# A change to a kernel

A Trainium2 kernel in raw Bass. Each change is traced through the code before it is run; then its result is given, and at the end why.

## The inputs

The reference program's inputs, by name, type and shape:

~~~text
x: float32 [1250, 1024]
src: int32 [40000]
dst: int32 [40000]
L0_gnn_W1: float32 [1024, 1024]
L0_gnn_b1: float32 [1024]
L0_gnn_gamma: float32 [1024]
L0_gnn_beta: float32 [1024]
L0_gnn_W2: float32 [1024, 1024]
L0_gnn_b2: float32 [1024]
L0_mix_Wq: float32 [1024, 1024]
L0_mix_Wk: float32 [1024, 1024]
L0_mix_Wv: float32 [1024, 1024]
L0_mix_proj: float32 [64, 256]
L0_mix_Wo: float32 [1024, 1024]
L0_mix_bo: float32 [1024]
L0_ffn_Wr: float32 [8, 1024]
L0_ffn_W1: float32 [8, 512, 1024]
L0_ffn_W2: float32 [8, 1024, 256]
~~~

## The kernel

This version passes the check below. Parts that the changes do not touch are left out, as marked.

~~~python
from contextlib import ExitStack
import numpy as np
import concourse.bass as bass
from concourse import mybir
F32 = mybir.dt.float32
F32R = mybir.dt.float32r
# ... lines 7 to 12 stand in the diff
N, D = 1250, 1024
T = 125
NT = N // T
KD = D // 128
CW = 418
NP = 3 * CW
# ... lines 19 to 22 left out
NG = NCH // GC
HEADS, DH, FEAT = 16, 64, 256
PAIRS = HEADS // 2
EXP, FF = 8, 256
BN_EPS, LN_EPS, ATT_EPS = 1e-5, 1e-5, 1e-8
COMBOS = ((0, 0), (0, 1), (1, 0))
def slab_steps():
    s = [("H", 1, f) for f in range(KD)] + [("H", 2, f) for f in range(KD)]
    s += [("V", 0), ("K", 0), ("Q", 0)]
# ... lines 32 to 39 stand in the diff
def steps():
    o = [("LNA",)]
    for b in range(NT):
        o.append(("G", b))
# ... lines 44 to 51 left out
    def with_split(key):
        n = SLAB[key] + 1
        return ([("P", n)] if n < len(SLABS) else []) + [key]
# ... lines 55 to 70 left out
    for p in range(PAIRS):
        more = p + 1 < PAIRS
# ... lines 73 to 82 left out
    for f in range(KD):
        o += with_split(("O", f))
        if f:
            o.append(("OT", f - 1))
    o += [("OT", KD - 1), ("LN2",), ("FL", 0)]
    for j in range(NT):
# ... lines 89 to 120 stand in the diff
        small = lambda name, shape, dt=F32: ctx.enter_context(nc.sbuf_tensor(name, shape, dt))
        ident = small("ident", [128, 128])
        onesf = small("onesf", [128, 128])
        zeros = small("zeros", [128, 128], BF16)
# ... lines 125 to 138 left out
        nw = small("nw", [128, 6 * NT])
# ... lines 140 to 143 left out
        rstd = small("rstd", [T, NT])
        bst = small("bst", [128, 3 * 6])
        bmv = small("bmv", [128, 2])
        bsc = small("bsc", [128, 2])
# ... lines 148 to 153 stand in the diff
        BIG = 2 * KD * NP * 4
        big = [at("big_hi", 0, [128, KD, NP], F32R), at("big_lo", BIG // 2, [128, KD, NP], F32R)]
        slab_raw = [at(f"slab_raw{s}", BIG + 4096 * s, [128, KD * 128]) for s in range(2)]
        slab_p = [[at(f"slab_{'hl'[q]}{s}", BIG + 8192 + 8192 * s + 4096 * q, [128, KD, 128], F32R)
                   for q in range(2)] for s in range(2)]
        R = BIG + 24576
# ... lines 160 to 201 left out
        acc = at("acc", R, [T, NT, D])
        gnn_in = [at(f"gnn_in{s}", R + 40960 + 5024 * s, [128, NP]) for s in range(2)]
        otmp = [at(f"otmp{s}", R + 51008 + 5024 * s, [128, NP]) for s in range(2)]
# ... lines 205 to 234 stand in the diff
        oh_ready = [sem(f"oh_ready{j}") for j in range(GC)]
        oh_used = [sem(f"oh_used{j}") for j in range(GC)]
        diag_added = sem("diag_added")
# ... lines 238 to 263 left out
        gnn_landed = [sem(f"gnn_landed{s}") for s in range(2)]
        xr_landed = [sem(f"xr_landed{s}") for s in range(2)]
        ln2_var = sem("ln2_var")
# ... lines 267 to 275 stand in the diff
        dve_done = sem("dve_done")
        wr_zeroed = sem("wr_zeroed")
        wr_hi = sem("wr_hi")
# ... lines 279 to 281 left out
        def chunks(ap):
            return ap.rearrange("p (q c) -> p q c", c=CW)
        def cols(ps, rows_=128):
            return ps[:rows_, :].rearrange("p (q c) -> p q c", c=512)[:, :, :CW]
        def blocks(ps, n, w, rows_):
            return ps[:rows_, :n * 128].rearrange("p (j c) -> p j c", c=128)[:, :, :w]
# ... lines 288 to 293 left out
        def _(sp):
            sp.dma_start(dsti[:, :], dst_cols).then_inc(edges_in, 16)
            sp.dma_start(srci[:, :], src_cols).then_inc(edges_in, 16)
            sp.dma_start(grp_i[:, :], dst_groups).then_inc(edges_in, 16)
# ... lines 298 to 314 left out
            for k in ORDER:
# ... lines 316 to 320 left out
                elif k[0] == "LNB":
                    i = k[1]
                    sp.wait_ge(act_done, ACTED[k])
# ... lines 324 to 328 left out
                    sp.dma_start(xs_d[0].rearrange("f p (j c) -> j p f c", c=128)[i],
                                 x0t[i % 2][:, :].rearrange("p (f c) -> p f c", c=128)
                                 ).then_inc(x0_stored[i % 2], 16)
# ... lines 332 to 337 stand in the diff
                        load_xs(2, 0)
                        load_xs(2, 1)
                    if t + 2 < KD:
                        sp.wait_ge(dve_done, DVED[k])
                        load_xs(layer, t + 2)
                elif k[0] == "P":
                    n = k[1]
                    if n + 2 < len(SLABS):
                        sp.wait_ge(dve_done, DVED[k])
                        sp.dma_start(slab_raw[n % 2][:, :], slabs[n + 2]).then_inc(slab_landed[n % 2], 16)
                elif k[0] == "HT":
                    sp.wait_ge(act_done, ACTED[k])
                    sp.dma_start(xs_d[1][k[1]], hout[:, :]).then_inc(h_stored, 16)
                elif k[0] == "H" and k[1] == 2:
                    f = k[2]
                    sp.wait_ge(act_done, ACTED[k])
# ... lines 354 to 382 left out
                elif k[0] == "AP":
                    if k[1] + 2 < KD:
                        sp.wait_ge(dve_done, DVED[k])
                        sp.dma_start(at_in[k[1] % 2][:, :], at_d[k[1] + 2]).then_inc(at_landed[k[1] % 2], 16)
                elif k[0] == "O":
                    f = k[1]
                    if f + 2 < KD:
                        sp.wait_ge(dve_done, DVED[k])
                        sp.dma_start(gnn_in[f % 2][:, :], gnn_d[f + 2]).then_inc(gnn_landed[f % 2], 16)
                elif k[0] == "OT":
                    f = k[1]
                    if f + 2 < KD:
                        sp.wait_ge(dve_done, DVED[k])
                        sp.dma_start(x_in[f % 2][:, :, :],
                                     x.rearrange("(j p) (f c) -> f p j c", p=T, c=128)[f + 2]
# ... lines 398 to 416 stand in the diff
            pool.memset(onesf[:, :], 1.0).then_inc(memset_done, 1)
            pool.memset(eps[:, :], LN_EPS).then_inc(memset_done, 1)
            pool.memset(adj[:, :, N:NP].bitcast(F32), 0.0).then_inc(memset_done, 1)
            pool.memset(dinv_b[:, N:NP], 0.0).then_inc(memset_done, 1)
# ... lines 421 to 425 left out
            for k in ORDER:
                if k[0] == "G":
# ... lines 428 to 430 left out
                    pool.wait_ge(act_done, ACTED[k])
                    blk = cnt[b % 2][:, T * b:T * b + T]
                    pool.tensor_tensor(blk, blk, ident[:T, :T], ALU.add).then_inc(diag_added, 1)
                elif k[0] == "MP":
                    pool.wait_ge(dve_done, DVED[("XT", 0)])
# ... lines 436 to 440 left out
                elif k[0] == "LNB":
                    i = k[1]
                    pool.wait_ge(act_done, ACTED[k])
                    pool.wait_ge(pe_landed[i % 2], 16 * (i // 2 + 1))
                    if i >= 2:
# ... lines 446 to 451 stand in the diff
            def link(ins):
                links[0] += 1
                ins.then_inc(achain, 1)
                act.wait_ge(achain, links[0])
            def done(k, ins, free=True):
                ins.then_inc(act_done, 1)
            copy = lambda o, i, **kw: act.activation(o, i, ACT.Copy, **kw)
            for k in ORDER:
# ... lines 460 to 462 left out
                if kind in PSUM_KINDS:
                    u, s = FULL[k], slot_of(k)
                    ps = slot[s]
                    if kind not in ("Z", "VA"):
                        act.wait_ge(psum_full, u)
                if kind == "LNA":
                    for i in range(NT):
# ... lines 470 to 473 left out
                        ins = act.activation(xt[i % 2][:, :], dx[:, i, :], ACT.Square, accum_out=vsum[:, i:i + 1])
# ... lines 475 to 567 left out
                elif kind == "QP":
                    act.activation(chunks(qp_p[0][:, k[3], :]), cols(ps), ACT.Relu).then_inc(act_done, 1)
                elif kind == "AT":
# ... lines 571 to 574 left out
                    if p and h == 0:
                        act.wait_ge(dve_done, DVED[("RC", p - 1)])
                    o, a, b = 64 * h, 64 * h, 64 - 64 * h
                    copy(chunks(num[o:o + 64, :]), cols(ps)[a:a + 64])
                    ins = copy(chunks(nrm[o:o + 64, :]), cols(ps)[b:b + 64], bias=ATT_EPS)
                    ins.then_inc(act_done, 1)
                elif kind == "AP":
                    t = k[1]
                    act.wait_ge(at_landed[t % 2], 16 * (t // 2 + 1))
                    copy(big[0][:, t, :], at_in[t % 2][:, :]).then_inc(act_done, 1)
# ... lines 585 to 587 left out
                elif kind == "R":
                    copy(chunks(lgt[:, :]), cols(ps, 2 * EXP)).then_inc(act_done, 1)
                elif kind == "RT":
# ... lines 591 to 613 stand in the diff
            def link(ins):
                links[0] += 1
                ins.then_inc(chain, 1)
                dve.wait_ge(chain, links[0])
            def tt(o, a, b, op):
                return dve.tensor_tensor(o, a, b, op)
            def ts(o, a, s1, op0, s2=None, op1=None):
                return dve.tensor_scalar(o, a, s1, s2, op0, op1) if op1 is not None else \
                    dve.tensor_scalar(o, a, s1, None, op0)
# ... lines 623 to 661 left out
            for k in ORDER:
# ... lines 663 to 794 left out
                elif kind == "OT":
                    f = k[1]
                    dve.wait_ge(psum_full, u)
# ... lines 798 to 800 left out
                elif kind == "LN2":
                    dve.wait_ge(dve_done, DVED[("OT", KD - 1)])
# ... lines 803 to 806 left out
                    ts(nw[:T, 0:NT], l2mv[:, 1:2 * NT:2], LN_EPS, ALU.add).then_inc(ln2_var, 1)
                    dve.wait_ge(ln2_std, 1)
                    dve.wait_ge(ln2_var, 1)
                    link(newton(rstd[:, :], nw[:T, 0:NT], std[:T, :], NT, T, nw[:, NT:3 * NT]))
                elif kind == "FL":
# ... lines 812 to 817 stand in the diff
                    dve.wait_ge(act_done, ACTED[k])
                    dve.wait_ge(const_in, 16 * 4)
                    l_, rk, rt = lg[:, :, :], rank[:, :, :], rtmp[:, :, :]
                    two = lg2[:, :].rearrange("p (j e) -> p j e", e=2 * EXP)
# ... lines 822 to 832 left out
                    m1, m2, df, ex, w1, w2_ = (rsm[:, NT * i:NT * i + NT] for i in range(6))
# ... lines 834 to 837 left out
                    tt(df, m2, m1, ALU.subtract).then_inc(exp_in, 1)
                    dve.wait_ge(exp_out, 1)
                    link(ts(w2_, ex, 1.0, ALU.add))
                    link(dve.reciprocal(w1, w2_))
                    link(tt(w2_, ex, w1, ALU.mult))
# ... lines 843 to 874 stand in the diff
                u = FULL[k] - 1
                if u >= 2:
                    before = UNITS[u - 2]
# ... lines 878 to 885 stand in the diff
                        ten.wait_ge(act_done, ACTED[before])
            def slab_product(k, ps):
                n = SLAB[k]
                ten.wait_ge(dve_done, DVED[("P", n)])
                w = slab_p[n % 2]
                for kt in range(KD):
                    if k[0] == "O" and k[1] == 0:
                        ten.wait_ge(dve_done, DVED[("AP", kt)])
                    for c, (a, b) in enumerate(COMBOS):
                        for q in range(3):
                            mm = ten.matmul(ps[:, 512 * q:512 * q + CW], w[a][:, kt, :],
# ... lines 897 to 900 left out
            for k in ORDER:
# ... lines 902 to 907 left out
                if kind == "G":
# ... lines 909 to 924 left out
                    for to, at_, w in span:
                        mm = ten.matmul(ps[:T, to:to + w], zeros[:T, :T], iota_t[:, at_:at_ + w],
                                        start=False, stop=True, skip_group_check=True)
                    start = end
                elif kind == "GT":
                    b = k[1]
                    ten.wait_ge(diag_added, b + 1)
                    for j in range(NT):
                        mm = ten.transpose(ps[:T, 128 * j:128 * j + T], cnt[b % 2][:, T * j:T * j + T],
                                           ident[:T, :T])
                elif kind == "DB":
                    ten.wait_ge(diag_ready, 1)
                    for j in range(NT):
                        mm = ten.matmul(ps[:, 128 * j:128 * j + T], onesf[:T, :], diag[:, j, :],
                                        start=True, stop=True)
                elif kind == "Z":
                    _, layer, t = k
                    ten.wait_ge(dve_done, DVED[("ZP", layer, t)])
                    for j in range(NT):
                        for a in range(2):
                            for q in range(3):
# ... lines 946 to 960 stand in the diff
                        src_t = htmp[k[1] % 2]
                        ten.wait_ge(act_done, ACTED[("H", 1, k[1])])
                    elif kind == "VT":
                        src_t = vt
                        ten.wait_ge(act_done, ACTED[("V", k[1])])
                    else:
                        src_t = otmp[k[1] % 2]
                        ten.wait_ge(dve_done, DVED[("O", k[1])])
                    for j in range(NT):
                        mm = ten.transpose(ps[:T, 128 * j:128 * j + 128], src_t[:, T * j:T * j + T], ident[:, :])
                elif kind in ("XT", "FT"):
# ... lines 972 to 975 left out
                    else:
                        src_t = flat[i % 2]
                        ten.wait_ge(dve_done, DVED[("FL", i)])
                    for j in range(KD):
                        mm = ten.transpose(ps[:, 128 * j:128 * j + T], src_t[:, 128 * j:128 * j + 128],
# ... lines 981 to 1017 left out
                elif kind == "AT":
                    p, h = k[1], k[2]
                    ten.wait_ge(dve_done, DVED[("S", p)])
                    ten.wait_ge(dve_done, DVED[("QP", p, h, 1)])
                    for f in range(2):
                        for c, (a, b) in enumerate(COMBOS):
                            for q in range(3):
                                mm = ten.matmul(ps[:, 512 * q:512 * q + CW], s_p[a][:, h, f, :],
                                                qp_p[b][:, f, CW * q:CW * q + CW],
                                                start=(f == 0 and c == 0), stop=(f == 1 and c == 2))
                elif kind == "R":
                    ten.wait_ge(dve_done, DVED[("FT", NT - 1)])
                    for kt in range(KD):
                        for a in range(2):
                            for q in range(3):
                                mm = ten.matmul(ps[:, 512 * q:512 * q + CW],
                                                wr_p[a][:, 2 * EXP * kt:2 * EXP * kt + 128],
                                                big[a][:, kt, CW * q:CW * q + CW],
                                                start=(kt == 0 and a == 0), stop=(kt == KD - 1 and a == 1))
                elif kind == "RT":
                    ten.wait_ge(act_done, ACTED[("R",)])
# ... lines 1039 to 1058 stand in the diff
    ang = (pos * div).astype(np.float32)
    return np.stack([np.sin(ang), np.cos(ang)], axis=-1).reshape(N, D).astype(np.float32)
def kernel(x, src, dst, L0_gnn_W1, L0_gnn_b1, L0_gnn_gamma, L0_gnn_beta, L0_gnn_W2, L0_gnn_b2,
# ... lines 1062 to 1065 left out
    def columns(w):
        return np.asarray(w).reshape(KD, 128, KD, 128).transpose(2, 1, 0, 3).reshape(KD, 128, D)
    by_name = {("H", 1): columns(L0_gnn_W1), ("H", 2): columns(L0_gnn_W2), "V": columns(L0_mix_Wv),
# ... lines 1069 to 1077 stand in the diff
    arrays = {
        "x": f(x),
        "src_cols": f(src).reshape(NCH, CH).T, "dst_cols": f(dst).reshape(NCH, CH).T,
# ... lines 1081 to 1088 left out
        "group_no": np.concatenate([
            np.stack([np.arange(NG) + 1, NG - np.arange(NG)], axis=1),
            np.tile(np.arange(NT) * T, (NG, 1)), np.tile(np.arange(NT) * T + T, (NG, 1))], axis=1
        ).astype(np.float32),
# ... lines 1093 to 1104 stand in the diff
~~~

## The check

Each version is built for the chip and then run in the instruction-level simulator with its race detector on. The run must end, and the outputs must be finite and agree with the reference within bounds. A version can fail by a data race, a semaphore race, a deadlock, NaN or inf, wrong values, a read of memory that it has not written, or a refusal by the build. The simulator fills memory that was never written with NaN and refuses most reads of bytes that still belong to an earlier tile. The race detector takes semaphore waits and drains, with what follows from them, as order. Queue order serves between TensorE's matmuls and transposes, except in the row-tile case below; on another engine it does not order a compute instruction's write after an earlier compute instruction's read, whatever the distance. It also counts as data races, when nothing orders them, two engines on one PSUM bank and 32-partition quadrant, reads included; two matmuls from different row tiles of one tiling mode into one bank and quadrant; and two Pool instructions in which different Q7 cores both read or both write the same 16 partitions, the cores being counted from each operand's start partition. A wait on an engine's compute instruction covers its earlier compute instructions. Most reads of SBUF or PSUM bytes last written under another tensor's name are refused, padding included.

## Change 1, to the kernel above

~~~diff
--- before.py
+++ after.py
@@ -7,6 +7,7 @@
 BF16 = mybir.dt.bfloat16
 F16 = mybir.dt.float16
 I32 = mybir.dt.int32
+U32 = mybir.dt.uint32
 ALU = mybir.AluOpType
 ACT = mybir.ActivationFunctionType
 AX = mybir.AxisListType
@@ -32,8 +33,6 @@
     for p in range(1, PAIRS):
         s += [("K", p), ("Q", p), ("V", p)]
     s += [("O", f) for f in range(KD)]
-    for e in range(EXP):
-        s += [("GA", e, 0), ("VA", e, 0), ("GA", e, 1), ("VA", e, 1)]
     return s
 SLABS = slab_steps()
 SLAB = {k: n for n, k in enumerate(SLABS)}
@@ -89,32 +88,51 @@
         if j + 1 < NT:
             o.append(("FL", j + 1))
         o.append(("FT", j))
-    o += [("R",), ("RT",), ("W2P", 0)]
-    for e in range(EXP):
-        o += with_split(("GA", e, 0))
-        if e:
-            o += [("OUT", e - 1, j) for j in range(NT)] + [("W2P", e)]
-        for key in (("VA", e, 0), ("GA", e, 1), ("VA", e, 1)):
-            o += with_split(key)
-    o += [("OUT", EXP - 1, j) for j in range(NT)]
+    o += [("R",), ("RT",), ("PX",)]
     return o
 ORDER = steps()
 PSUM_KINDS = {"G", "GT", "DB", "Z", "H", "HT", "XT", "V", "VT", "K", "Q", "KK", "QP", "AT",
-              "O", "OT", "FT", "R", "RT", "S", "GA", "VA", "OUT"}
-ACT_KINDS = PSUM_KINDS - {"O", "OT", "OUT"} | {"P", "ZP", "KC", "AP", "W2P", "LNB", "MP"}
+              "O", "OT", "FT", "R", "RT", "PX", "S"}
+ACT_KINDS = PSUM_KINDS - {"O", "OT", "PX"} | {"P", "ZP", "KC", "AP", "LNB", "MP"}
 DVE_KINDS = {"ZP", "Z", "P", "XT", "VT", "K", "Q", "KK", "S", "QP", "RC", "AP", "O", "OT",
-             "FL", "FT", "RT", "W2P", "MP", "VA", "OUT"}
-def numbered(kinds):
-    return {k: n + 1 for n, k in enumerate(k for k in ORDER if k[0] in kinds)}
+             "FL", "FT", "RT", "PX", "MP"}
+def numbered(kinds, order=ORDER):
+    return {k: n + 1 for n, k in enumerate(k for k in order if k[0] in kinds)}
 FULL = numbered(PSUM_KINDS)
 ACTED = numbered(ACT_KINDS)
 DVED = numbered(DVE_KINDS)
 def slot_of(key):
     return (FULL[key] - 1) % 2
-def freed(key):
-    return (FULL[key] - 1) // 2 + 1
-def build(nc, x, src_cols, dst_cols, dst_groups, slabs, w2, wr, proj, feat_rows, consts, group_no, tie,
-          iota, pe, out):
+RT_ = 105
+NRT = 4
+CAP = NRT * RT_
+ROUNDS = -(-N // CAP)
+HALVES = FF // 128
+WS = 2 * HALVES
+NWS = EXP * WS
+def round_steps():
+    o = [("WP", 0), ("WP", 1), ("LS", 0), ("LS", 1), ("W2P", 0)] + [("XE", 0, i) for i in range(NRT)]
+    for e in range(EXP):
+        for n, key in enumerate((("GA", e, 0), ("VA", e, 0), ("GA", e, 1), ("VA", e, 1))):
+            m = WS * e + n + 2
+            o += [("WP", m)] if m < NWS else []
+            o.append(key)
+            if e + 1 < EXP and n >= 2:
+                o.append(("XE", e + 1, n - 2))
+        if e + 1 < EXP:
+            o += [("XE", e + 1, i) for i in range(2, NRT)] + [("W2P", e + 1)]
+        o += [("LS", e + 2)] if e + 2 < EXP else []
+        o += [("OUT", e, i) for i in range(NRT)]
+    return o
+ROUND = round_steps()
+WIDE = numbered({"XE", "OUT"}, ROUND)
+NARROW = numbered({"GA", "VA"}, ROUND)
+R_FULL = numbered({"XE", "OUT", "GA", "VA", "LS"}, ROUND)
+R_ACT = numbered({"WP", "W2P", "XE", "GA", "VA", "OUT"}, ROUND)
+R_DVE = numbered({"WP", "W2P", "XE", "VA", "LS"}, ROUND)
+WIDE_KEYS, NARROW_KEYS = list(WIDE), list(NARROW)
+def build(nc, x, src_cols, dst_cols, dst_groups, slabs, w1, w2, wr, proj, feat_rows, consts, group_no, tie,
+          iota, pe, blank, before, places, tokens, out):
     ctx = ExitStack()
     with ctx:
         sem = lambda name: ctx.enter_context(nc.semaphore(name))
@@ -148,6 +166,12 @@
         l2st = small("l2st", [T, 2 * 6])
         l2mv = small("l2mv", [T, 2 * NT])
         rw = small("rw", [T, NT * EXP])
+        place_no = small("place_no", [RT_, NRT])
+        token = [small(f"token{s}", [RT_, NRT], U32) for s in range(3)]
+        share = [small(f"share{s}", [RT_, NRT]) for s in range(3)]
+        ls_a = small("ls_a", [RT_, NRT])
+        ls_b = small("ls_b", [RT_, NRT])
+        rounds_n = small("rounds_n", [1, 1], I32)
         base = (nc.sbuf_base + 31) // 32 * 32
         def at(name, off, shape, dt=F32):
             return nc.alloc_sbuf_tensor_at(name, shape, dt, offset=base + off)
@@ -205,30 +229,51 @@
         x_in = [at(f"x_in{s}", R + 61056 + 5120 * s, [T, NT, 128]) for s in range(2)]
         at_in = [at(f"at_in{s}", R + 71296 + 5024 * s, [128, NP]) for s in range(2)]
         flat = [at(f"flat{s}", R + 40960 + 4096 * s, [T, D]) for s in range(2)]
-        a_p = [at(f"a_{'hl'[q]}", R + 40960 + 10048 * q, [128, 2, NP], F32R) for q in range(2)]
-        sil = at("sil", R + 61056, [128, NP])
-        actt = at("actt", R + 66080, [128, NP])
-        w2_raw = at("w2_raw", R + 71104, [128, 2, D])
-        w2_p = [at(f"w2_{'hl'[q]}", R + 79296 + 8192 * q, [128, 2, D], F32R) for q in range(2)]
         lg = at("lg", R + 61056, [T, NT, EXP])
-        lgt = at("lgt", R + 40960, [2 * EXP, NP])
-        lg2 = at("lg2", R + 45984, [T, NT * 2 * EXP])
+        lgt = at("lgt", R + 71680, [2 * EXP, NP])
+        lg2 = at("lg2", R + 76800, [T, NT * 2 * EXP])
         cmp_gt = at("cmp_gt", R + 61376, [T, NT, EXP * EXP])
         cmp_ge = at("cmp_ge", R + 66080, [T, NT, EXP * EXP])
         tie_t = at("tie_t", R + 95680, [T, EXP * EXP])
         rank = at("rank", R + 95936, [T, NT, EXP])
         rsm = at("rsm", R + 96256, [T, 8 * NT])
         rtmp = at("rtmp", R + 96576, [T, NT, EXP])
+        xe_p = [[at(f"xe_{'hl'[q]}{s}", 26880 * s + 13440 * q, [128, KD, CAP], F32R) for q in range(2)]
+                for s in range(2)]
+        ws_p = [[at(f"ws_{'hl'[q]}{s}", 53760 + 8192 * s + 4096 * q, [128, KD, 128], F32R)
+                 for q in range(2)] for s in range(3)]
+        pos = at("pos", 78336, [T, NT * EXP])
+        rec = at("rec", 78656, [T, NT, EXP, 6], BF16)
+        ws_raw = [at(f"ws_raw{s}", BIG + 4096 * s, [128, KD * 128]) for s in range(4)]
+        w2_raw = at("w2_raw", BIG + 16384, [128, 2, D])
+        xg = [at(f"xg{s}", R + 16384 * s, [RT_, NRT, D]) for s in range(2)]
+        y = [at(f"y{i}", R + 32768 + 4096 * i, [RT_, D]) for i in range(NRT)]
+        w2_p = [[at(f"w2_{'hl'[q]}{s}", R + 49152 + 16384 * s + 8192 * q, [128, 2, D], F32R)
+                 for q in range(2)] for s in range(2)]
+        a_p = [at(f"a_{'hl'[q]}", R + 81920 + 3360 * q, [128, 2, CAP], F32R) for q in range(2)]
+        sil = at("sil", R + 88640, [128, CAP])
+        actt = at("actt", R + 90336, [128, CAP])
+        hit = at("hit", R + 92032, [T, NT, CAP], BF16)
+        place_iota = at("place_iota", R + 100448, [T, CAP], F16)
+        before_t = at("before_t", R + 101312, [T, 2 * T], F16)
+        sel = at("sel", R + 101824, [T, NT * EXP], F16)
+        tok_t = at("tok_t", R + 97280, [T, NT, 3])
         slot = [ctx.enter_context(nc.psum_tensor(f"slot{s}", [128, 1536], F32)) for s in range(2)]
         kvb = ctx.enter_context(nc.psum_tensor("kvb", [128, 512], F32))
+        lsb = ctx.enter_context(nc.psum_tensor("lsb", [128, 512], F32))
+        wide = [ps_[:, 0:1024] for ps_ in slot]
+        narrow = [slot[0][:, 1024:1024 + CAP], slot[1][:, 1024:1024 + CAP], kvb[:, :CAP]]
         xn_d = nc.dram_tensor("xn_d", [N, D], F32, kind="Internal").ap()
         xs_d = [nc.dram_tensor(f"xs_d{i}", [KD, T, NT * 128], F32, kind="Internal").ap() for i in range(2)]
         gnn_d = nc.dram_tensor("gnn_d", [KD, 128, NP], F32, kind="Internal").ap()
         at_d = nc.dram_tensor("at_d", [KD, 128, NP], F32, kind="Internal").ap()
+        flat_d = nc.dram_tensor("flat_d", [N + CAP, D], F32, kind="Internal").ap()
         const_in = sem("const_in")
         edges_in = sem("edges_in")
         memset_done = sem("memset_done")
         chain = sem("chain")
+        round_chain = sem("round_chain")
+        sel_ready = sem("sel_ready")
         bounds_ready = sem("bounds_ready")
         keys_ready = sem("keys_ready")
         keys_max = sem("keys_max")
@@ -267,9 +312,22 @@
         ln2_std = sem("ln2_std")
         exp_in = sem("exp_in")
         exp_out = sem("exp_out")
+        blanks_in = sem("blanks_in")
+        lists_in = sem("lists_in")
+        flat_stored = [sem(f"flat_stored{s}") for s in range(2)]
+        x2_stored = sem("x2_stored")
+        rounds_ready = sem("rounds_ready")
+        ws_landed = [sem(f"ws_landed{s}") for s in range(4)]
         w2_landed = sem("w2_landed")
+        hits_ready = sem("hits_ready")
+        gathered = [sem(f"gathered{s}") for s in range(2)]
         act_made = sem("act_made")
-        out_stored = sem("out_stored")
+        sp_passed = sem("sp_passed")
+        pool_passed = sem("pool_passed")
+        added = sem("added")
+        expert_full = sem("expert_full")
+        expert_act = sem("expert_act")
+        expert_dve = sem("expert_dve")
         psum_full = sem("psum_full")
         slot_free = [sem(f"slot_free{s}") for s in range(2)]
         act_done = sem("act_done")
@@ -332,6 +390,8 @@
                 elif k[0] == "DEG":
                     load_xs(1, 0)
                     load_xs(1, 1)
+                    sp.dma_start(flat_d[N:N + CAP, :], blank).then_inc(blanks_in, 16)
+                    sp.dma_start(out[N:N + CAP, :], blank).then_inc(blanks_in, 16)
                 elif k[0] == "ZP":
                     _, layer, t = k
                     if layer == 2 and t == 0:
@@ -398,19 +458,36 @@
                                      ).then_inc(xr_landed[f % 2], 16)
                     if f == KD - 1:
                         sp.wait_ge(dve_done, DVED[k])
-                        sp.dma_start(w2_raw[:, :, :].rearrange("p a c -> p (a c)"), w2[0]).then_inc(w2_landed, 16)
                         sp.dma_start(tie_t[:, :], tie).then_inc(const_in, 16)
-                elif k[0] == "W2P":
-                    e = k[1]
-                    if e + 1 < EXP:
-                        sp.wait_ge(dve_done, DVED[k])
-                        sp.dma_start(w2_raw[:, :, :].rearrange("p a c -> p (a c)"), w2[e + 1]
-                                     ).then_inc(w2_landed, 16)
-                elif k[0] == "OUT" and k[1] == EXP - 1:
-                    j = k[2]
+                        sp.dma_start(place_iota[:, :], iota[:, 0:CAP]).then_inc(lists_in, 16)
+                        sp.dma_start(before_t[:, :], before).then_inc(lists_in, 16)
+                        sp.dma_start(place_no[:, :], places).then_inc(lists_in, 16)
+                        sp.dma_start(tok_t[:, :, :].rearrange("p j c -> p (j c)"), tokens).then_inc(lists_in, 16)
+                        for j in range(NT):
+                            sp.dma_start(out[T * j:T * j + T, :], acc[:, j, :]).then_inc(x2_stored, 16)
+                elif k[0] == "FL":
+                    j = k[1]
                     sp.wait_ge(dve_done, DVED[k])
-                    sp.dma_start(out[T * j:T * j + T, :], acc[:, j, :]).then_inc(out_stored, 16)
-            sp.wait_ge(out_stored, 16 * NT)
+                    sp.dma_start(flat_d[T * j:T * j + T, :], flat[j % 2][:, :]).then_inc(flat_stored[j % 2], 16)
+            sp.wait_ge(rounds_ready, 1)
+            rounds = sp.value_load(rounds_n[0:1, 0:1], min_val=1, max_val=ROUNDS)
+            with sp.Fori(0, rounds) as r:
+                def load_ws(m):
+                    sp.dma_start(ws_raw[m % 4][:, :], w1[m]).then_inc(ws_landed[m % 4], 16)
+                def load_w2(e):
+                    sp.dma_start(w2_raw[:, :, :].rearrange("p a c -> p (a c)"), w2[e]).then_inc(w2_landed, 16)
+                for m in range(4):
+                    load_ws(m)
+                load_w2(0)
+                for k in ROUND:
+                    if k[0] == "WP" and k[1] + 4 < NWS:
+                        sp.wait_ge(expert_dve, r * len(R_DVE) + R_DVE[k])
+                        load_ws(k[1] + 4)
+                    elif k[0] == "W2P" and k[1] + 1 < EXP:
+                        sp.wait_ge(expert_dve, r * len(R_DVE) + R_DVE[k])
+                        load_w2(k[1] + 1)
+                sp.wait_ge(expert_dve, (r + 1) * len(R_DVE))
+                sp.sem_inc(sp_passed, 1)
         @block.gpsimd
         def _(pool):
             pool.memset(zeros[:, :], 0.0).then_inc(memset_done, 1)
@@ -446,6 +523,35 @@
                         pool.wait_ge(x0_stored[i % 2], 16 * (i // 2))
                     pool.tensor_tensor(x0t[i % 2][:, :], xn[i % 2][:, :], pet[i % 2][:, :], ALU.add
                                        ).then_inc(x0_ready, 1)
+            pool.wait_ge(blanks_in, 32)
+            pool.wait_ge(x2_stored, 16 * NT)
+            for s in range(2):
+                pool.wait_ge(flat_stored[s], 16 * NT // 2)
+            pool.wait_ge(rounds_ready, 1)
+            rounds = pool.value_load(rounds_n[0:1, 0:1], min_val=1, max_val=ROUNDS)
+            with pool.Fori(0, rounds) as r:
+                def gather(e):
+                    pool.wait_ge(expert_dve, r * len(R_DVE) + R_DVE[("LS", e)])
+                    if e >= 2:
+                        pool.wait_ge(expert_full, r * len(R_FULL) + R_FULL[("XE", e - 2, NRT - 1)])
+                    pool.sem_inc(pool_passed, 1)
+                    for i in range(NRT):
+                        pool.indirect_dma_start(xg[e % 2][:, i, :], None, flat_d,
+                                                bass.IndirectOffsetOnAxis(ap=token[e % 3][:, i:i + 1], axis=0)
+                                                ).then_inc(gathered[e % 2], 16)
+                gather(0)
+                gather(1)
+                for e in range(EXP):
+                    if e + 2 < EXP:
+                        gather(e + 2)
+                    if e:
+                        pool.wait_ge(added, r * (16 * NRT * EXP) + 16 * NRT * e)
+                    for i in range(NRT):
+                        pool.wait_ge(expert_act, r * len(R_ACT) + R_ACT[("OUT", e, i)])
+                        pool.sem_inc(pool_passed, 1)
+                        pool.indirect_dma_start(out, bass.IndirectOffsetOnAxis(ap=token[e % 3][:, i:i + 1], axis=0),
+                                                y[i][:, :], None, compute_op=ALU.add).then_inc(added, 16)
+                pool.wait_ge(added, (r + 1) * (16 * NRT * EXP))
         @block.scalar
         def _(act):
             links = [0]
@@ -591,23 +697,53 @@
                     copy(lg2[:, :], ps[:T, :NT * 2 * EXP]).then_inc(act_done, 1)
                     act.wait_ge(exp_in, 1)
                     act.activation(rsm[:, 3 * NT:4 * NT], rsm[:, 2 * NT:3 * NT], ACT.Exp).then_inc(exp_out, 1)
-                elif kind == "W2P":
-                    e = k[1]
-                    act.wait_ge(w2_landed, 16 * (e + 1))
-                    if e:
-                        act.wait_ge(psum_full, FULL[("OUT", e - 1, NT - 1)])
-                    copy(w2_p[0][:, :, :], w2_raw[:, :, :]).then_inc(act_done, 1)
-                elif kind == "GA":
-                    e, t = k[1], k[2]
-                    if e == 0 and t == 0:
-                        act.wait_ge(dve_done, DVED[("RT",)])
-                    elif 2 * e + t:
-                        act.wait_ge(act_made, 2 * e + t)
-                    act.activation(chunks(sil[:, :]), cols(ps), ACT.Silu).then_inc(act_done, 1)
-                elif kind == "VA":
-                    e, t = k[1], k[2]
-                    act.wait_ge(act_made, 2 * e + t + 1)
-                    copy(a_p[0][:, t, :], actt[:, :]).then_inc(act_done, 1)
+            act.wait_ge(rounds_ready, 1)
+            rounds = act.value_load(rounds_n[0:1, 0:1], min_val=1, max_val=ROUNDS)
+            with act.Fori(0, rounds) as r:
+                def full(k):
+                    act.wait_ge(expert_full, r * len(R_FULL) + R_FULL[k])
+                for k in ROUND:
+                    kind = k[0]
+                    if kind == "WP":
+                        m = k[1]
+                        act.wait_ge(ws_landed[m % 4], r * (16 * NWS // 4) + 16 * (m // 4 + 1))
+                        if m >= 3:
+                            full(NARROW_KEYS[m - 3])
+                        copy(ws_p[m % 3][0][:, :, :], ws_raw[m % 4][:, :].rearrange("p (k c) -> p k c", c=128)
+                             ).then_inc(expert_act, 1)
+                    elif kind == "W2P":
+                        e = k[1]
+                        act.wait_ge(w2_landed, r * (16 * EXP) + 16 * (e + 1))
+                        if e >= 2:
+                            full(("OUT", e - 2, NRT - 1))
+                        copy(w2_p[e % 2][0][:, :, :], w2_raw[:, :, :]).then_inc(expert_act, 1)
+                    elif kind == "XE":
+                        e, i = k[1:]
+                        full(k)
+                        copy(xe_p[e % 2][0][:, :, RT_ * i:RT_ * i + RT_],
+                             blocks(wide[(WIDE[k] - 1) % 2], KD, RT_, 128)).then_inc(expert_act, 1)
+                    elif kind == "GA":
+                        n = 2 * k[1] + k[2]
+                        full(k)
+                        if n:
+                            act.wait_ge(act_made, r * (2 * EXP) + n)
+                        act.activation(sil[:, :], narrow[(NARROW[k] - 1) % 3], ACT.Silu
+                                       ).then_inc(expert_act, 1)
+                    elif kind == "VA":
+                        e, t = k[1:]
+                        n = 2 * e + t
+                        act.wait_ge(act_made, r * (2 * EXP) + n + 1)
+                        if e and t == 0:
+                            full(("OUT", e - 1, NRT - 1))
+                        copy(a_p[0][:, t, :], actt[:, :]).then_inc(expert_act, 1)
+                    elif kind == "OUT":
+                        e, i = k[1:]
+                        full(k)
+                        if e:
+                            act.wait_ge(added, r * (16 * NRT * EXP) + 16 * NRT * e)
+                        copy(y[i][:, :], wide[(WIDE[k] - 1) % 2][:RT_, :], scale=share[e % 3][:, i:i + 1]
+                             ).then_inc(expert_act, 1)
+                act.wait_ge(added, (r + 1) * (16 * NRT * EXP))
         @block.vector
         def _(dve):
             links = [0]
@@ -812,6 +948,7 @@
                     j = k[1]
                     if j >= 2:
                         dve.wait_ge(psum_full, FULL[("FT", j - 2)])
+                        dve.wait_ge(flat_stored[j % 2], 16 * (j // 2))
                     ts(flat[j % 2][:, :], acc[:, j, :], l2mv[:, 2 * j:2 * j + 1], ALU.subtract,
                        rstd[:, j:j + 1], ALU.mult).then_inc(dve_done, 1)
                 elif kind == "RT":
@@ -843,32 +980,98 @@
                     bc = lambda a: a.unsqueeze(2).to_broadcast([T, NT, EXP])
                     rw3 = rw[:, :].rearrange("p (j e) -> p j e", e=EXP)
                     ts(rt, rk, 1.0, ALU.is_equal)
+                    ts(sel[:, :], rk.rearrange("p j e -> p (j e)"), 1.5, ALU.is_lt).then_inc(sel_ready, 1)
                     link(ts(rw3, rk, 0.0, ALU.is_equal))
                     tt(rt, rt, bc(w2_), ALU.mult)
                     link(tt(rw3, rw3, bc(w1), ALU.mult))
                     tt(rw3, rw3, rt, ALU.add).then_inc(dve_done, 1)
-                elif kind == "W2P":
-                    dve.wait_ge(act_done, ACTED[k])
-                    tt(w2_p[1][:, :, :], w2_raw[:, :, :], w2_p[0][:, :, :].bitcast(F32), ALU.subtract
-                       ).then_inc(dve_done, 1)
-                elif kind == "VA":
-                    e, t = k[1], k[2]
+                elif kind == "PX":
                     dve.wait_ge(psum_full, u)
-                    dve.wait_ge(act_done, ACTED[("GA", e, t)])
-                    tt(chunks(actt[:, :]), cols(ps), chunks(sil[:, :]), ALU.mult).then_inc(act_made, 1)
-                    dve.wait_ge(act_done, ACTED[k])
-                    tt(a_p[1][:, t, :], actt[:, :], a_p[0][:, t, :].bitcast(F32), ALU.subtract
-                       ).then_inc(dve_done, 1)
-                elif kind == "OUT":
-                    e, j = k[1], k[2]
-                    dve.wait_ge(psum_full, u)
-                    if e:
-                        dve.wait_ge(dve_done, DVED[("OUT", e - 1, j)])
-                    else:
-                        dve.wait_ge(dve_done, DVED[("RT",)])
-                    dve.scalar_tensor_tensor(out=acc[:, j, :], in0=ps[:T, :D],
-                                             scalar=rw[:, j * EXP + e:j * EXP + e + 1],
-                                             in1=acc[:, j, :], op0=ALU.mult, op1=ALU.add).then_inc(dve_done, 1)
+                    dve.wait_ge(dve_done, DVED[("RT",)])
+                    rt = rtmp[:, :, :].rearrange("p j e -> p (j e)")
+                    link(ts(rt, rank[:, :, :].rearrange("p j e -> p (j e)"), 1.5, ALU.is_gt,
+                            float(4 * CAP * ROUNDS), ALU.mult))
+                    tt(pos[:, :], rt, ps[:T, 0:NT * EXP], ALU.add)
+                    longest, more = nw[0:1, 0:1], nw[0:1, 1:2]
+                    link(dve.tensor_reduce(longest, ps[0:1, 512:512 + EXP], AX.X, ALU.max))
+                    link(ts(more, longest, float(CAP), ALU.is_gt, 1.0, ALU.add))
+                    for n in range(2, ROUNDS):
+                        link(dve.scalar_tensor_tensor(out=more, in0=longest, scalar=float(CAP * n), in1=more,
+                                                      op0=ALU.is_gt, op1=ALU.add))
+                    dve.tensor_copy(rounds_n[:, :], more).then_inc(rounds_ready, 1)
+                    r3 = rec[:, :, :, :].rearrange("p j e c -> p (j e) c")
+                    for c in range(3):
+                        dve.tensor_copy(rec[:, :, :, c], tok_t[:, :, c:c + 1].to_broadcast([T, NT, EXP]))
+                    link(dve.tensor_copy(r3[:, :, 3], rw[:, :]))
+                    link(tt(rt, rw[:, :], r3[:, :, 3], ALU.subtract))
+                    link(dve.tensor_copy(r3[:, :, 4], rt))
+                    link(tt(rt, rt, r3[:, :, 4], ALU.subtract))
+                    dve.tensor_copy(r3[:, :, 5], rt).then_inc(dve_done, 1)
+            dve.wait_ge(rounds_ready, 1)
+            dve.wait_ge(dve_done, DVED[("PX",)])
+            rounds = dve.value_load(rounds_n[0:1, 0:1], min_val=1, max_val=ROUNDS)
+            with dve.Fori(0, rounds) as r:
+                r_links = [0]
+                LINKS = 7 * EXP + 1
+                def r_link(ins):
+                    r_links[0] += 1
+                    ins.then_inc(round_chain, 1)
+                    dve.wait_ge(round_chain, r * LINKS + r_links[0])
+                def acted(k):
+                    dve.wait_ge(expert_act, r * len(R_ACT) + R_ACT[k])
+                for k in ROUND:
+                    kind = k[0]
+                    if kind == "WP":
+                        m = k[1]
+                        acted(k)
+                        tt(ws_p[m % 3][1][:, :, :].rearrange("p k c -> p (k c)"), ws_raw[m % 4][:, :],
+                           ws_p[m % 3][0][:, :, :].bitcast(F32).rearrange("p k c -> p (k c)"), ALU.subtract
+                           ).then_inc(expert_dve, 1)
+                    elif kind == "W2P":
+                        p_ = w2_p[k[1] % 2]
+                        acted(k)
+                        tt(p_[1][:, :, :], w2_raw[:, :, :], p_[0][:, :, :].bitcast(F32), ALU.subtract
+                           ).then_inc(expert_dve, 1)
+                    elif kind == "LS":
+                        e = k[1]
+                        if e:
+                            dve.wait_ge(expert_full, r * len(R_FULL) + R_FULL[("LS", e - 1)])
+                            dve.wait_ge(expert_dve, r * len(R_DVE) + R_DVE[("LS", e - 1)])
+                        for j in range(NT):
+                            c = EXP * j + e
+                            ins = ts(hit[:, j, :], place_iota[:, :], pos[:, c:c + 1], ALU.is_equal)
+                        ins.then_inc(hits_ready, 1)
+                        dve.wait_ge(expert_full, r * len(R_FULL) + R_FULL[k])
+                        got = lsb[:RT_, 0:8 * NRT].rearrange("p (i c) -> p i c", c=8)
+                        r_link(ts(ls_a[:, :], got[:, :, 0], -1.0, ALU.mult, 1.0, ALU.add))
+                        r_link(tt(ls_a[:, :], ls_a[:, :], place_no[:, :], ALU.mult))
+                        r_link(tt(ls_a[:, :], ls_a[:, :], got[:, :, 1], ALU.add))
+                        r_link(dve.scalar_tensor_tensor(out=ls_a[:, :], in0=got[:, :, 2], scalar=float(T),
+                                                        in1=ls_a[:, :], op0=ALU.mult, op1=ALU.add))
+                        r_link(dve.tensor_copy(ls_b[:, :], got[:, :, 5]))
+                        r_link(tt(ls_b[:, :], ls_b[:, :], got[:, :, 4], ALU.add))
+                        r_link(tt(share[e % 3][:, :], ls_b[:, :], got[:, :, 3], ALU.add))
+                        dve.tensor_copy(token[e % 3][:, :], ls_a[:, :]).then_inc(expert_dve, 1)
+                    elif kind == "XE":
+                        e, i = k[1:]
+                        acted(k)
+                        at_ = slice(RT_ * i, RT_ * i + RT_)
+                        tt(xe_p[e % 2][1][:, :, at_], blocks(wide[(WIDE[k] - 1) % 2], KD, RT_, 128),
+                           xe_p[e % 2][0][:, :, at_].bitcast(F32), ALU.subtract).then_inc(expert_dve, 1)
+                    elif kind == "VA":
+                        e, t = k[1:]
+                        n = 2 * e + t
+                        dve.wait_ge(expert_full, r * len(R_FULL) + R_FULL[k])
+                        acted(("GA", e, t))
+                        if n:
+                            dve.wait_ge(expert_dve, r * len(R_DVE) + R_DVE[("VA", (n - 1) // 2, (n - 1) % 2)])
+                        tt(actt[:, :], narrow[(NARROW[k] - 1) % 3], sil[:, :], ALU.mult
+                           ).then_inc(act_made, 1)
+                        acted(k)
+                        tt(a_p[1][:, t, :], actt[:, :], a_p[0][:, t, :].bitcast(F32), ALU.subtract
+                           ).then_inc(expert_dve, 1)
+                r_link(ts(pos[:, :], pos[:, :], float(CAP), ALU.subtract))
+                dve.wait_ge(added, (r + 1) * (16 * NRT * EXP))
         @block.tensor
         def _(ten):
             def free_slot(k):
@@ -878,8 +1081,6 @@
                     if before[0] in LAST_READER_DVE:
                         if before[0] == "Z":
                             ten.wait_ge(z_scaled, (before[1] - 1) * KD + before[2] + 1)
-                        elif before[0] == "VA":
-                            ten.wait_ge(act_made, 2 * before[1] + before[2] + 1)
                         else:
                             ten.wait_ge(dve_done, DVED[before])
                     else:
@@ -946,15 +1147,13 @@
                                 mm = ten.matmul(ps[:, 512 * q:512 * q + CW], xs_p[t % 2][a][:, j, :],
                                                 adj[:, j, CW * q:CW * q + CW],
                                                 start=(j == 0 and a == 0), stop=(j == NT - 1 and a == 1))
-                elif kind in ("H", "V", "K", "Q", "O", "GA", "VA"):
+                elif kind in ("H", "V", "K", "Q", "O"):
                     if kind == "H" and k[2] == 0:
                         ten.wait_ge(dve_done, DVED[("Z", k[1], KD - 1)])
                     if kind == "Q" and k[1] == 0:
                         ten.wait_ge(dve_done, DVED[("MP",)])
                     if kind == "V" and k[1] == 0:
                         ten.wait_ge(dve_done, DVED[("XT", NT - 1)])
-                    if kind == "GA" and k[1] == 0 and k[2] == 0:
-                        ten.wait_ge(dve_done, DVED[("FT", NT - 1)])
                     mm = slab_product(k, ps)
                 elif kind in ("HT", "VT", "OT"):
                     if kind == "HT":
@@ -1039,20 +1238,89 @@
                     for j in range(NT):
                         mm = ten.transpose(ps[:T, 2 * EXP * j:2 * EXP * j + 2 * EXP], lgt[:, T * j:T * j + T],
                                            ident[:2 * EXP, :2 * EXP])
-                elif kind == "OUT":
-                    e, j = k[1], k[2]
-                    if j == 0:
-                        ten.wait_ge(dve_done, DVED[("VA", e, 1)])
-                        ten.wait_ge(dve_done, DVED[("W2P", e)])
-                    for f in range(2):
-                        for c, (a, b) in enumerate(COMBOS):
-                            for q in range(2):
-                                mm = ten.matmul(ps[:T, 512 * q:512 * q + 512], a_p[a][:, f, T * j:T * j + T],
-                                                w2_p[b][:, f, 512 * q:512 * q + 512],
-                                                start=(f == 0 and c == 0), stop=(f == 1 and c == 2))
+                elif kind == "PX":
+                    ten.wait_ge(sel_ready, 1)
+                    ten.wait_ge(lists_in, 16 * 4)
+                    ten.matmul(ps[:T, 0:NT * EXP], before_t[:, 0:T], sel[:, :], start=True, stop=False,
+                               skip_group_check=True)
+                    for j in range(NT - 1):
+                        ten.matmul(ps[:T, EXP * (j + 1):NT * EXP].rearrange("p (j e) -> p j e", e=EXP),
+                                   before_t[:, T:],
+                                   sel[:, EXP * j:EXP * j + EXP].unsqueeze(1).to_broadcast([T, NT - 1 - j, EXP]),
+                                   start=False, stop=(j == NT - 2), skip_group_check=True)
+                    for j in range(NT):
+                        mm = ten.matmul(ps[:T, 512:512 + EXP], before_t[:, T:], sel[:, EXP * j:EXP * j + EXP],
+                                        start=(j == 0), stop=(j == NT - 1))
                 mm.then_inc(psum_full, 1)
+            ten.wait_ge(rounds_ready, 1)
+            ten.wait_ge(dve_done, DVED[("PX",)])
+            rounds = ten.value_load(rounds_n[0:1, 0:1], min_val=1, max_val=ROUNDS)
+            with ten.Fori(0, rounds) as r:
+                def dved(k):
+                    ten.wait_ge(expert_dve, r * len(R_DVE) + R_DVE[k])
+                def acted(k):
+                    ten.wait_ge(expert_act, r * len(R_ACT) + R_ACT[k])
+                for k in ROUND:
+                    kind = k[0]
+                    if kind in ("XE", "OUT"):
+                        n = WIDE[k] - 1
+                        ps = wide[n % 2]
+                        if n >= 2:
+                            before_ = WIDE_KEYS[n - 2]
+                            (dved if before_[0] == "XE" else acted)(before_)
+                    if kind == "LS":
+                        e = k[1]
+                        ten.wait_ge(hits_ready, r * EXP + e + 1)
+                        if e:
+                            dved(("LS", e - 1))
+                        for j in range(NT):
+                            for i in range(NRT):
+                                mm = ten.matmul(lsb[:RT_, 8 * i:8 * i + 6], hit[:, j, RT_ * i:RT_ * i + RT_],
+                                                rec[:, j, e, :], start=(j == 0 and i == 0), stop=(j == NT - 1),
+                                                skip_group_check=True)
+                    elif kind == "XE":
+                        e, i = k[1:]
+                        if i == 0:
+                            ten.wait_ge(gathered[e % 2], r * (16 * NRT * EXP // 2) + 16 * NRT * (e // 2 + 1))
+                        for j in range(KD):
+                            mm = ten.transpose(ps[:, 128 * j:128 * j + RT_], xg[e % 2][:, i, 128 * j:128 * j + 128],
+                                               ident[:RT_, :RT_])
+                    elif kind in ("GA", "VA"):
+                        m = NARROW[k] - 1
+                        ps = narrow[m % 3]
+                        if m >= 3:
+                            before_ = NARROW_KEYS[m - 3]
+                            if before_[0] == "GA":
+                                acted(before_)
+                            else:
+                                ten.wait_ge(act_made, r * (2 * EXP) + 2 * before_[1] + before_[2] + 1)
+                        dved(("WP", m))
+                        if kind == "GA" and k[2] == 0:
+                            dved(("XE", k[1], NRT - 1))
+                        w, xe = ws_p[m % 3], xe_p[k[1] % 2]
+                        for kt in range(KD):
+                            for c, (a, b) in enumerate(COMBOS):
+                                mm = ten.matmul(ps, w[a][:, kt, :], xe[b][:, kt, :],
+                                                start=(kt == 0 and c == 0), stop=(kt == KD - 1 and c == 2))
+                    elif kind == "OUT":
+                        e, i = k[1:]
+                        if i == 0:
+                            dved(("VA", e, 1))
+                            dved(("W2P", e))
+                        for f in range(HALVES):
+                            for c, (a, b) in enumerate(COMBOS):
+                                for q in range(2):
+                                    mm = ten.matmul(ps[:RT_, 512 * q:512 * q + 512],
+                                                    a_p[a][:, f, RT_ * i:RT_ * i + RT_],
+                                                    w2_p[e % 2][b][:, f, 512 * q:512 * q + 512],
+                                                    start=(f == 0 and c == 0), stop=(f == 1 and c == 2))
+                    else:
+                        continue
+                    mm.then_inc(expert_full, 1)
+                ten.wait_ge(expert_act, (r + 1) * len(R_ACT))
+                ten.wait_ge(expert_dve, (r + 1) * len(R_DVE))
 UNITS = [k for k in ORDER if k[0] in PSUM_KINDS]
-LAST_READER_DVE = {"Z", "XT", "FT", "VT", "K", "Q", "KK", "QP", "S", "O", "OT", "VA", "OUT"}
+LAST_READER_DVE = {"Z", "XT", "FT", "VT", "K", "Q", "KK", "QP", "S", "O", "OT", "PX"}
 def encoding():
     pos = np.arange(N, dtype=np.float32)[:, None]
     div = np.exp(np.arange(0, D, 2, dtype=np.float32) * np.float32(-np.log(10000.0) / D)).astype(np.float32)
@@ -1069,9 +1337,8 @@
                "K": columns(L0_mix_Wk), "Q": columns(L0_mix_Wq), "O": columns(L0_mix_Wo)}
     w1 = np.asarray(L0_ffn_W1).reshape(EXP, 2, 2, 128, KD, 128).transpose(0, 1, 2, 5, 4, 3)
     w1 = w1.reshape(EXP, 2, 2, 128, D)
+    w1 = np.stack([w1[key[1], int(key[0] == "GA"), key[2]] for key in NARROW_KEYS])
     def slab(key):
-        if key[0] in ("GA", "VA"):
-            return w1[key[1], int(key[0] == "GA"), key[2]]
         return by_name[key[:2] if key[0] == "H" else key[0]][key[-1]]
     f = np.asarray
     as_cols = lambda v: f(v).reshape(KD, 128).T
@@ -1093,12 +1360,18 @@
         "tie": np.tile(np.tril(np.ones((EXP, EXP), np.float32), -1).reshape(1, -1), (T, 1)),
         "iota": np.tile(np.arange(N, dtype=np.float16)[None], (T, 1)),
         "pe": encoding(),
+        "w1": w1,
+        "blank": np.zeros((CAP, D), np.float32),
+        "before": np.concatenate([np.triu(np.ones((T, T)), 1), np.ones((T, T))], axis=1).astype(np.float16),
+        "places": (N + np.arange(CAP)).reshape(NRT, RT_).T.astype(np.float32),
+        "tokens": np.stack([np.ones((T, NT)), np.tile(np.arange(T)[:, None], (1, NT)),
+                            np.tile(np.arange(NT), (T, 1))], axis=2).reshape(T, NT * 3).astype(np.float32),
     }
     arrays = {k: np.ascontiguousarray(v) for k, v in arrays.items()}
     nc = bacc.Bacc("TRN2", target_bir_lowering=False, num_devices=1)
     args = {k: nc.dram_tensor(k + "_dram", v.shape, mybir.dt.from_np(v.dtype), kind="ExternalInput").ap()
             for k, v in arrays.items()}
-    out = nc.dram_tensor("out_dram", (N, D), F32, kind="ExternalOutput").ap()
+    out = nc.dram_tensor("out_dram", (N + CAP, D), F32, kind="ExternalOutput").ap()
     build(nc, **args, out=out)
     r = run_bass_kernel_spmd(nc, [{k + "_dram": v for k, v in arrays.items()}], core_ids=[0])
-    return r.results[0]["out_dram"]
+    return r.results[0]["out_dram"][:N]
~~~

### Trace

1. Hunks, in order.
 - Header: adds U32.
 - Step lists: drop GA/VA/OUT from ORDER, add PX, add ROUND with its WIDE, NARROW, R_FULL, R_ACT and R_DVE counts.
 - Small tiles: place_no, `token` ×3, `share` ×3, ls_a, ls_b, rounds_n.
 - Placed buffers: lgt, lg2, w2_p, w2_raw, a_p, sil and actt move; xe_p, ws_p, pos, rec, ws_raw, xg, y, hit and others are new; lsb takes a PSUM bank; flat_d in DRAM; new semaphores.
 - SP: blanks, x2 stores of acc into out, flat stores, and a round loop loading ws_raw and w2_raw.
 - Pool: gathers from flat_d, accumulating scatters into out.
 - ACT, DVE, PE: round loops. Host: new arrays, out of N + CAP rows.

2. PSUM. Two slots of 1536 fp32 are 3 banks each, plus kvb and lsb: 8 of 8 banks. `wide` takes banks 0 and 1 of each slot, `narrow` bank 2 of each and kvb. Does PE collide with a reader? At n >= 2 PE waits DVE for XE (its second reader, after ACT) or ACT for OUT. For narrow, `acted(before_)` or `act_made` covers the one reader. For lsb, `dved(("LS", e - 1))` stands before the next LS. These close it.

3. The lsb group sets start only at j = 0, i = 0. By the Trainium skill's PSUM page, first_mm clears the bits of the whole bank over the written quadrants, so columns 8i for i = 1..3 overwrite at j = 0 and accumulate afterwards. PX likewise clears bank 0 once and adds to suffixes. Columns 512..519 are a second bank with their own start. Values are sound.

4. Overlays. xe_p ends at 53760, ws_p at 78336, pos at 78656, rec at 79616, below BIG = 80256. The last reader of big is R on PE; DVE writes pos after `dve.wait_ge(psum_full, u)` for PX. ws_raw and w2_raw fill BIG..BIG+24576 over the slabs; SP waits rounds_ready first. xg lies over acc: Pool waits x2_stored 160, flat_stored 80 each and rounds_ready. hit (R+92032..100432) covers rank, rtmp and tok_t, but DVE waits `DVED[("PX",)]` before the loop. Closed. The space total cannot be formed, because lines 160 to 201 and the small tiles are partly left out.

5. flat is double-buffered and now stored. At j = 2 DVE waits flat_stored[0] >= 16; at j = 9 flat_stored[1] >= 64. Each ends at 80. The move of lgt keeps ACT from writing over flat while a store reads it. Closed.

6. Weights. WP m writes ws_p[m % 3] after the full count of unit m − 3. At m = 3 that is GA(0,0). The raw buffer m % 4 is refilled only after DVE's subtract of WP m. The landed count per round is 16·32/4 = 128 for each semaphore. SP ends the round at the whole DVE count, so the next round's loads cannot pass a reader. Closed.

7. Activations. sil is rewritten after act_made n, actt after expert_dve of the previous VA, and a_p at t = 0 after OUT(e − 1, 3). For xe_p, XE(e + 2) fills in body e + 1 after its PE unit; that full count lies behind expert e's GA and VA on PE. Closed.

8. Counts on DVE: 7 links per LS and one at the end, `LINKS = 7 * EXP + 1`. hit is rewritten after LS(e − 1) is full. pos is changed after LS 7 was full, which followed the last hit read. Closed. Could Pool and ACT deadlock? Pool at e = 0 does gather(2), which needs LS 2, printed before OUT 0. At e = 1 gather(3) needs LS 3, printed before OUT 1. XE 2 needs gather(2), issued already. No cycle.

9. y: ACT at e >= 1 waits added >= 64·e, so the scatters of e − 1 have finished before y is rewritten. Rows of one expert are distinct: real tokens once each, and blanks N + place. Across experts Pool waits `added`. Closed for data values.

10. share and token have three copies. Is copy e % 3 free when LS(e + 3) writes it? ROUND puts LS(e + 2) in body e before OUT(e), so LS 3 stands in body 1, after VA(1,1), XE(2,·) and W2P 2, and before OUT(1). It writes `share[0]` and `token[0]`.
 - share[0] is read by ACT's OUT(0,i). DVE has by then waited `acted(("GA", 1, 1))`, behind those copies on ACT in ACT's count. Closed.
 - token[0] is read by the scatters of expert 0: `bass.IndirectOffsetOnAxis(ap=token[e % 3][:, i:i + 1], axis=0)`, issued by Pool only after `expert_act` reaches OUT(0,i).

11. Which wait could put those scatters before `dve.tensor_copy(token[e % 3][:, :], ls_a[:, :])` of LS 3?
 - DVE in LS 3 waits expert_full LS 2, expert_dve LS 2, and expert_full LS 3. PE's LS 3 waits hits_ready and LS 2 on DVE. None comes from Pool.
 - DVE before it: XE(2,·) follows `gathered[0]` for gather(2). Pool issues gather(2) at the head of its trip e = 0, before it even waits for OUT(0,0). It does not cover the scatter.
 - ACT before it: OUT(0,i) has no wait on added, as `if e:` is false; W2P 2 waits PE's OUT(0,3). The first ACT wait for scatter 0 is `added` >= 64 in OUT(1,0), which follows LS 3 and is not awaited by it.
 - Pool's trip e = 1 begins with gather(3), which waits for LS 3; that orders the gather after the write, not the write after the scatter.
 - pool_passed is raised beside each scatter, yet no printed line waits on it, and the name is new.
 The path is open: DVE may overwrite token[0] while scatter 0 still has to read its offsets.

12. Does the same occur later? LS(e + 3) in body e + 1 meets scatters e, and the newest scatter wait behind it is ACT's OUT(e) with added >= 64·e, which covers only e − 1. So e = 0 to 4 each leave this pair unordered, in every round. The round boundary itself is safe: DVE waits added (r + 1)·512. The gather side is safe too: gather(e) was seen through gathered, XE and DVE well before LS(e + 3).

13. Forecast: the rest closes, including PSUM banks and value arithmetic. The pair DVE write of `token[e % 3]` against the indirect scatter's offset read by expert e has no ordering chain. A detector that takes waits and drains as order will meet it at LS 3 of the first round. It is structural, not a matter of timing, so a data race is the expected first failure; unseen space limits remain a small alternative.

Verdict before the run: it fails with a data race (chance of passing: 10 in 100).

### Result

The version failed with a data race.

~~~text
RaceCondition: Single-core race (core 0)
WRITE(token0) without proper synchronization with prior op READ(token0) that updates added to 16, but this WRITE only waited on added >= 0.
Prior Instruction I-873 :  PL DMACopy out=[dt.float32@out_dram_set:[[1024, 1670], [1, 1024]]] in=[dt.float32@y0_161_set:[[1024, 105], [1, 1024]], dt.uint32@token0_set:[[4, 105], [1, 1]], R[Pool_last_index_871]] queue=qPoolDynamic mode=Copy oob_is_err=True cce_op=AluOpType.add single_packet=False ant_dge_precooked=False  update:S[added]+=16
Current Instruction I-4933 : DVE TensorCopy wait:S[round_chain]>=R[DVE_tmp_4930] out=[dt.uint32@token0_set:[[4, 105], [1, 4]]] in=[dt.float32@ls_a_set:[[4, 105], [1, 4]]]  update:S[expert_dve]++1
~~~

## Trying a fix

Step 11 found this: I-4933 is LS 3's copy into token0, I-873 a scatter of expert 0 reading its offsets there, and `added >= 0` is DVE's missing wait. From LS 3 on, DVE must wait for all scatters of expert e - 3, just before that copy.

~~~diff
--- before.py
+++ after.py
@@ -1052,4 +1052,6 @@
                         r_link(tt(ls_b[:, :], ls_b[:, :], got[:, :, 4], ALU.add))
                         r_link(tt(share[e % 3][:, :], ls_b[:, :], got[:, :, 3], ALU.add))
+                        if e >= 3:
+                            dve.wait_ge(added, r * (16 * NRT * EXP) + 16 * NRT * (e - 2))
                         dve.tensor_copy(token[e % 3][:, :], ls_a[:, :]).then_inc(expert_dve, 1)
                     elif kind == "XE":
~~~

LS 3 now waits for 64 on `added` beyond the round's base, LS 7 for 320: exactly experts 0 to e - 3. Pool raises the next 64 only after its own wait for that count, so the partial count is sound. Scatter e - 3 needs nothing later than LS e - 1, so no cycle forms. The remaining risk is a hidden second fault, such as the four unordered scatters into `out`, or one in left-out lines; passing is likely. Chance of passing: 76 in 100.

The patched version passed the check.

The run confirms that the wait closes the race and makes no deadlock; the patched version was not run on a chip. The patch cures the fault, and waits for no scatter later than those of expert e - 3, the last that read the copy; Pool itself waits for the earlier ones before it issues these. It gives up letting the `token` copy of LS e run ahead of expert e - 3's scatters. A fourth `token` copy would be another cure: ACT's wait for those scatters in OUT would then come before each rewrite, and DVE waits for a later step of ACT. That was not tried.

## Why change 1 failed

The rule is that a write after a read on another engine needs a wait, and the message counts the read of the offsets as part of the indirect DMA, whose completion `added` signals. The check states the first part; the Trainium skill's architecture page calls unsynchronised concurrent access a real hazard. Before the change there were no token lists, so nothing had to protect them.

On a chip, a late Pool could add expert 0's rows at expert 3's tokens; not run, and likely only if Pool falls about a body behind.

The trace in hindsight. The trace's forecast was right. Step 11 decided it, and step 10 had placed LS 3 before OUT(1).

Recounted: 57 links per round, 128 per `ws_landed` semaphore, 512 for `added`, and experts 0 to 4 exposed in step 12; the patch's `e >= 3` covers the same five. The space total in step 4 rested on left-out lines; the build that reached the simulator and the pass of the patched version settle it.

To carry over. When a list of DMA offsets rotates through a few copies, find for each rewrite a wait, its own or one that it follows through other waits, that covers the completion of every indirect DMA that reads that copy. A wait on the gather does not cover a later scatter that uses the same list.
